# A change to a kernel

A Trainium2 kernel in Tile. Each change is traced through the code before it is run; then its result is given, and at the end why.

## The reference

~~~python
import numpy as np
import jax
import jax.numpy as jnp
def _softmax(x, axis=-1):
    return jax.nn.softmax(x, axis=axis)
def _gelu(x):
    return jax.nn.gelu(x, approximate=True)
def _silu(x):
    return jax.nn.silu(x)
def _sigmoid(x):
    return jax.nn.sigmoid(x)
def _layernorm(x, axis=-1, eps=1e-05):
    m = jnp.mean(x, axis=axis, keepdims=True)
    v = jnp.var(x, axis=axis, keepdims=True)
    return (x - m) / jnp.sqrt(v + eps)
def _scatter_add(tgt, idx, src, axis=0):
    return tgt.at[idx].add(src)
def _segment_sum(src, seg, n):
    return jax.ops.segment_sum(src, seg, n)
kernel_name = 'mk_recurrent_d1_jaxref_r4_19e06c'
def setup_inputs(seed: int=0):
    np.random.seed(seed)
    _w = jnp.asarray
    def _L0_attn_setup():
        import jax, jax.numpy as jnp
        import numpy as np
        EMBED_DIM = 256
        NUM_HEADS = 16
        CONTEXT = 250
        MAX_PERIOD = 10000.0
        HEAD_DIM = EMBED_DIM // NUM_HEADS
        def _apply_rope(q, k):
            B, H, T, D = q.shape
            ds = jnp.arange(D // 2, dtype=jnp.float32)
            freqs = jnp.exp(ds * (-np.log(MAX_PERIOD) * 2.0 / D))
            ts = jnp.arange(T, dtype=jnp.float32)
            ang = ts[:, None] * freqs[None, :]
            cos = jnp.cos(ang)
            sin = jnp.sin(ang)
            def rot(x):
                xr = x.reshape(B, H, T, D // 2, 2)
                xa, xb = (xr[..., 0], xr[..., 1])
                ya = xa * cos - xb * sin
                yb = xa * sin + xb * cos
                return jnp.stack([ya, yb], axis=-1).reshape(B, H, T, D)
            return (rot(q), rot(k))
        key = jax.random.key(seed)
        k1, k2, k3 = jax.random.split(key, 3)
        B, T = (2, 512)
        query = jax.random.normal(k1, (B, T, EMBED_DIM), jnp.float32)
        in_proj_w = jax.random.normal(k2, (3 * EMBED_DIM, EMBED_DIM), jnp.float32) * EMBED_DIM ** (-0.5)
        out_proj_w = jax.random.normal(k3, (EMBED_DIM, EMBED_DIM), jnp.float32) * EMBED_DIM ** (-0.5)
        return {'query': query, 'in_proj_w': in_proj_w, 'out_proj_w': out_proj_w}
    _L0_attn_in = _L0_attn_setup()
    def _L0_ffn_setup():
        import jax, jax.numpy as jnp
        import numpy as np
        import math
        D_IN = 256
        FEATURES = (1024, 1024, 256)
        BATCH, SEQ = (8, 512)
        def _conn_dense(kernel_bool, x):
            w = jnp.where(kernel_bool, jnp.float32(1.0), jnp.float32(-1.0))
            return x @ w
        key = jax.random.key(seed)
        kx, kk0, kk1, kk2 = jax.random.split(key, 4)
        x = jax.random.normal(kx, (BATCH, SEQ, D_IN), dtype=jnp.float32)
        k0 = jax.random.randint(kk0, (2 * D_IN, FEATURES[0]), 0, 2).astype(jnp.bool_)
        k1 = jax.random.randint(kk1, (FEATURES[0], FEATURES[1]), 0, 2).astype(jnp.bool_)
        k2 = jax.random.randint(kk2, (FEATURES[1], FEATURES[2]), 0, 2).astype(jnp.bool_)
        s0 = jnp.asarray(1.0 / math.sqrt(2 * D_IN), dtype=jnp.float32)
        s1 = jnp.asarray(1.0 / math.sqrt(FEATURES[0]), dtype=jnp.float32)
        s2 = jnp.asarray(1.0 / math.sqrt(FEATURES[1]), dtype=jnp.float32)
        return {'x': x, 'k0': k0, 'k1': k1, 'k2': k2, 's0': s0, 's1': s1, 's2': s2}
    _L0_ffn_in = _L0_ffn_setup()
    _d = {'L0_attn_query': _L0_attn_in['query'], 'L0_attn_in_proj_w': _L0_attn_in['in_proj_w'], 'L0_attn_out_proj_w': _L0_attn_in['out_proj_w'], 'L0_ffn_k0': _L0_ffn_in['k0'], 'L0_ffn_k1': _L0_ffn_in['k1'], 'L0_ffn_k2': _L0_ffn_in['k2'], 'L0_ffn_s0': _L0_ffn_in['s0'], 'L0_ffn_s1': _L0_ffn_in['s1'], 'L0_ffn_s2': _L0_ffn_in['s2']}
    _x0 = _d['L0_attn_query']
    _d['L0_attn_query'] = jax.random.normal(jax.random.fold_in(jax.random.key(seed), 1), (8, 512, 256), dtype=_x0.dtype)
    del _x0
    return _d
def reference(L0_attn_query, L0_attn_in_proj_w, L0_attn_out_proj_w, L0_ffn_k0, L0_ffn_k1, L0_ffn_k2, L0_ffn_s0, L0_ffn_s1, L0_ffn_s2):
    def _L0_attn_ref(query, in_proj_w, out_proj_w):
        import jax, jax.numpy as jnp
        import numpy as np
        EMBED_DIM = 256
        NUM_HEADS = 16
        CONTEXT = 250
        MAX_PERIOD = 10000.0
        HEAD_DIM = EMBED_DIM // NUM_HEADS
        def _apply_rope(q, k):
            B, H, T, D = q.shape
            ds = jnp.arange(D // 2, dtype=jnp.float32)
            freqs = jnp.exp(ds * (-np.log(MAX_PERIOD) * 2.0 / D))
            ts = jnp.arange(T, dtype=jnp.float32)
            ang = ts[:, None] * freqs[None, :]
            cos = jnp.cos(ang)
            sin = jnp.sin(ang)
            def rot(x):
                xr = x.reshape(B, H, T, D // 2, 2)
                xa, xb = (xr[..., 0], xr[..., 1])
                ya = xa * cos - xb * sin
                yb = xa * sin + xb * cos
                return jnp.stack([ya, yb], axis=-1).reshape(B, H, T, D)
            return (rot(q), rot(k))
        B, T, E = query.shape
        H, D = (NUM_HEADS, HEAD_DIM)
        proj = query @ in_proj_w.T
        qkv = proj.reshape(B, T, 3, H, D)
        q = jnp.transpose(qkv[:, :, 0], (0, 2, 1, 3))
        k = jnp.transpose(qkv[:, :, 1], (0, 2, 1, 3))
        v = jnp.transpose(qkv[:, :, 2], (0, 2, 1, 3))
        q, k = _apply_rope(q, k)
        pos = jnp.arange(T)
        delta = pos[:, None] - pos[None, :]
        mask = (delta >= 0) & (delta < CONTEXT)
        scores = jnp.einsum('bhtd,bhsd->bhts', q, k) * D ** (-0.5)
        scores = jnp.where(mask[None, None, :, :], scores, jnp.finfo(scores.dtype).min)
        attn = jax.nn.softmax(scores, axis=-1)
        x = jnp.einsum('bhts,bhsd->bhtd', attn, v)
        x = jnp.transpose(x, (0, 2, 1, 3)).reshape(B, T, E)
        return x @ out_proj_w.T
    def _L0_ffn_ref(x, k0, k1, k2, s0, s1, s2):
        import jax, jax.numpy as jnp
        import numpy as np
        import math
        D_IN = 256
        FEATURES = (1024, 1024, 256)
        BATCH, SEQ = (8, 512)
        def _conn_dense(kernel_bool, x):
            w = jnp.where(kernel_bool, jnp.float32(1.0), jnp.float32(-1.0))
            return x @ w
        h = jnp.concatenate([x, -x], axis=-1)
        h = s0 * _conn_dense(k0, h)
        h = jax.nn.relu(h) * 2
        h = s1 * _conn_dense(k1, h)
        h = jax.nn.relu(h) * 2
        h = s2 * _conn_dense(k2, h)
        return h
    x = L0_attn_query
    xn = _layernorm(x, axis=-1)
    s = _L0_attn_ref(xn, L0_attn_in_proj_w, L0_attn_out_proj_w)
    g = _silu(_L0_ffn_ref(xn, L0_ffn_k0, L0_ffn_k1, L0_ffn_k2, L0_ffn_s0, L0_ffn_s1, L0_ffn_s2))
    x = x + s * g
    return x
~~~

## The kernel

This version passes the check below.

~~~python
import heapq
import itertools
from contextlib import ExitStack
import concourse.bass as bass
import concourse.tile as tile
from concourse import mybir
from concourse.bass import ds, ts
from concourse.masks import make_identity
from concourse._compat import with_exitstack
F32 = mybir.dt.float32
F32R = mybir.dt.float32r
U8 = mybir.dt.uint8
AF = mybir.ActivationFunctionType
ALU = mybir.AluOpType
HEADS = 16
CONTEXT = 250
MAX_PERIOD = 10000.0
EPS = 1e-5
MASKED = -1e30
LEAST, MOST = 1e-20, 1e30
@with_exitstack
def tile_attention_times_gated_ffn(
    ctx: ExitStack,
    tc: tile.TileContext,
    x: bass.AP,
    w_qkv: bass.AP,
    w_o: bass.AP,
    k0: bass.AP,
    k1: bass.AP,
    k2: bass.AP,
    s: bass.AP,
    rope: bass.AP,
    out: bass.AP,
):
    nc = tc.nc
    P = 128
    B, T, E = x.shape
    H = HEADS
    D = E // H
    NT = T // P
    EC = E // P
    F0, F1 = k0.shape[1], k1.shape[1]
    NF0, NF1 = F0 // P, F1 // P
    SEEN = (CONTEXT + P) // 2 * 2
    WIN = 3 * P
    NG = H // 4
    assert CONTEXT <= 2 * P and D == 16 and EC == 2 and NT == 4 and NG == 4
    const = ctx.enter_context(tc.tile_pool(name="const", bufs=1))
    xpool = ctx.enter_context(tc.tile_pool(name="xpool", bufs=3))
    one = ctx.enter_context(tc.tile_pool(name="one", bufs=1))
    stacks = ctx.enter_context(tc.tile_pool(name="stacks", bufs=2))
    turned = ctx.enter_context(tc.tile_pool(name="turned", bufs=1))
    work = ctx.enter_context(tc.tile_pool(name="work", bufs=2))
    small = ctx.enter_context(tc.tile_pool(name="small", bufs=4))
    hpool = ctx.enter_context(tc.tile_pool(name="hpool", bufs=1))
    dram = ctx.enter_context(tc.tile_pool(name="dram", bufs=2, space=bass.MemoryType.DRAM))
    PSUM = bass.MemoryType.PSUM
    ps_s = ctx.enter_context(tc.tile_pool(name="ps_s", bufs=2, space=PSUM))
    ps_o = ctx.enter_context(tc.tile_pool(name="ps_o", bufs=1, space=PSUM))
    ps_m = ctx.enter_context(tc.tile_pool(name="ps_m", bufs=3, space=PSUM))
    xs = {}
    def load_x(b, t):
        xs[b, t] = xpool.tile([P, E], F32, tag=f"x{t}", name=f"x_{b}_{t}")
        nc.sync.dma_start(xs[b, t], x[b, ts(t, P), :])
    raw = ctx.enter_context(ExitStack())
    raw_pool = raw.enter_context(tc.tile_pool(name="raw", bufs=1))
    s_sb = const.tile([P, 3], F32, name="s_sb")
    wqkv_sb = const.tile([P, EC, 3 * E], F32, name="wqkv_sb")
    wo_sb = const.tile([P, EC, E], F32, name="wo_sb")
    rope_sb = const.tile([P, 2, T], F32, name="rope_sb")
    kb0 = raw_pool.tile([P, 2 * EC, F0], U8, name="kb0")
    kb1 = raw_pool.tile([P, NF0, F1], U8, name="kb1")
    kb2 = raw_pool.tile([P, NF1, E], U8, name="kb2")
    nc.scalar.dma_start(s_sb, s.partition_broadcast(P))
    nc.scalar.dma_start(kb0, k0.rearrange("(c p) f -> p c f", p=P))
    for t in range(NT):
        load_x(0, t)
    nc.scalar.dma_start(wqkv_sb, w_qkv.rearrange("(c p) f -> p c f", p=P))
    nc.sync.dma_start(rope_sb, rope.rearrange("i p t -> p i t"))
    nc.sync.dma_start(kb1, k1.rearrange("(c p) f -> p c f", p=P))
    nc.sync.dma_start(kb2, k2.rearrange("(c p) f -> p c f", p=P))
    nc.sync.dma_start(wo_sb, w_o.rearrange("(c p) f -> p c f", p=P))
    ident = const.tile([P, P], F32, name="ident")
    make_identity(nc, ident)
    ones = const.tile([P, 1], F32, name="ones")
    nc.gpsimd.memset(ones, 1.0)
    minus_half = const.tile([P, NT], F32, name="minus_half")
    nc.gpsimd.memset(minus_half, -0.5)
    v_pads = []
    for i in range(2):
        vp = const.tile([P, NT, H * (D + 1) + D], F32, name=f"v_pad{i}")
        nc.gpsimd.memset(vp, 1.0)
        v_pads.append(vp)
    counts = const.tile([P, B], F32, name="counts")
    w0_sb = const.tile([P, EC, F0], F32R, name="w0_sb")
    w1_sb = const.tile([P, NF0, F1], F32R, name="w1_sb")
    w2_sb = const.tile([P, NF1, E], F32R, name="w2_sb")
    sgn = const.tile([P, 3], F32, name="sgn")
    sgn2 = const.tile([P, 3], F32, name="sgn2")
    sgnn = const.tile([P, 3], F32, name="sgnn")
    scales = const.tile([P, 2], F32, name="scales")
    def signs():
        nc.vector.tensor_scalar(sgn2, s_sb, 0.0, None, ALU.is_gt)
        nc.vector.tensor_scalar(sgnn, s_sb, 0.0, None, ALU.is_lt)
        nc.vector.tensor_tensor(sgn, sgn2, sgnn, ALU.subtract)
        nc.vector.tensor_scalar(sgn2, sgn, 2.0, None, ALU.mult)
        nc.vector.tensor_scalar(sgnn, sgn, -1.0, None, ALU.mult)
    def make_w0(c):
        nc.vector.tensor_tensor(w0_sb[:, c], kb0[:, c], kb0[:, EC + c], ALU.subtract)
    def make_w1(c, engine):
        if engine is nc.scalar:
            nc.scalar.activation(
                w1_sb[:, c], kb1[:, c], AF.Identity, bias=sgnn[:, 1:2], scale=sgn2[:, 1:2]
            )
        else:
            engine.tensor_scalar(
                w1_sb[:, c], kb1[:, c], sgn2[:, 1:2], sgnn[:, 1:2], ALU.mult, ALU.add
            )
    def make_w2():
        nc.gpsimd.tensor_scalar(w2_sb, kb2, 2.0, -1.0, ALU.mult, ALU.add)
        mag = small.tile([P, 3], F32, tag="mag", name="mag")
        nc.vector.tensor_tensor(mag, s_sb, sgn, ALU.mult)
        nc.vector.tensor_scalar(
            mag[:, 0:1], mag[:, 0:1], 8.0, mag[:, 1:2], ALU.mult, ALU.mult
        )
        nc.vector.tensor_tensor(scales[:, 0:1], mag[:, 0:1], s_sb[:, 2:3], ALU.mult)
        nc.vector.tensor_scalar(scales[:, 1:2], scales[:, 0:1], -1.0, None, ALU.mult)
    SEQ = 42.0
    L1, L2, L3 = 0.87, 3.45, 1.87
    states = {}
    def run(pieces):
        clock, count_, due = 0.0, itertools.count(), []
        def follow(at, more):
            for delay, f in more if isinstance(more, list) else ():
                heapq.heappush(due, (at + delay, next(count_), f))
        for _, cost, f in sorted(pieces, key=lambda piece: piece[0]):
            while due and due[0][0] <= clock:
                at, _, g = heapq.heappop(due)
                follow(at, g())
            more = f()
            clock += cost
            follow(clock, more)
        while due:
            at, _, g = heapq.heappop(due)
            follow(at, g())
    def stats(b):
        st = states[b] = {"v": v_pads[b % 2]}
        mv = small.tile([P, NT, 2], F32, tag="mv", name=f"mv_{b}")
        rstd = small.tile([P, NT], F32, tag="rstd", name=f"rstd_{b}")
        for t in range(NT):
            bn = small.tile([P, 6], F32, tag="bn", name=f"bn_{b}_{t}")
            nc.vector.bn_stats(bn, xs[b, t])
            nc.vector.bn_aggr(mv[:, t, :], bn)
        nc.vector.tensor_scalar(rstd, mv[:, :, 1], EPS, None, ALU.add)
        nc.gpsimd.tensor_tensor(rstd, rstd, minus_half, ALU.pow)
        st["mv"], st["rstd"] = mv, rstd
    def norm(b, t):
        st = states[b]
        xn = st["xn", t] = work.tile([P, E], F32, tag="xn", name=f"xn_{b}_{t}")
        nc.vector.tensor_scalar(
            xn, xs[b, t], st["mv"][:, t, 0:1], st["rstd"][:, t : t + 1],
            ALU.subtract, ALU.mult,
        )
    def turn_x(b, t):
        st = states[b]
        xn = st.pop(("xn", t))
        if t == 0:
            st["xT"] = one.tile([P, EC, T], F32, tag="xT", name=f"xT_{b}")
            for p in "hl":
                st["x" + p] = one.tile([P, EC, T], F32R, tag="x" + p, name=f"x{p}_{b}")
        pt = ps_m.tile([P, EC, P], F32, tag="mm", name=f"xnT_ps_{b}_{t}")
        for c in range(EC):
            nc.tensor.transpose(pt[:, c, :], xn[:, ts(c, P)], ident)
        hi, lo = (st["x" + p][:, :, ts(t, P)] for p in "hl")
        def parts_():
            nc.scalar.mul(hi, pt, sgn[:, 0:1])
            nc.vector.tensor_copy(st["xT"][:, :, ts(t, P)], pt)
        def low():
            nc.vector.scalar_tensor_tensor(
                lo, pt, sgn[:, 0:1], hi.bitcast(F32), ALU.mult, ALU.subtract
            )
        return [(0.0, parts_), (0.5, low)]
    def project_v(b, t):
        st = states[b]
        v = ps_m.tile([P, H, D], F32, tag="mm", name=f"v_ps_{b}_{t}")
        for c in range(EC):
            nc.tensor.matmul(
                v.rearrange("p h d -> p (h d)"),
                st["xT"][:, c, ts(t, P)],
                wqkv_sb[:, c, 2 * E :],
                start=(c == 0),
                stop=(c == EC - 1),
            )
        vs = st["v"][:, t, : H * (D + 1)].rearrange("p (h d) -> p h d", d=D + 1)
        return [(0.0, lambda: nc.scalar.copy(vs[:, :, 0:D], v))]
    def project(b, what, part):
        st = states[b]
        col = E * "qk".index(what) + P * "ab".index(part)
        ps = ps_m.tile([P, T], F32, tag="mm", name=f"{what}{part}_ps_{b}")
        for c in range(EC):
            nc.tensor.matmul(
                ps, wqkv_sb[:, c, ds(col, P)], st["xT"][:, c, :],
                start=(c == 0), stop=(c == EC - 1),
            )
        m = turned.tile(
            [P, 2, T], F32, tag=f"m{part}", name=f"m_{what}{part}_{b}",
            bufs=2 if part == "a" else 1,
        )
        st[what, part] = m
        def times(i):
            nc.vector.tensor_tensor(
                m[:, i], ps, rope_sb[:, i if part == "a" else 1 - i], ALU.mult
            )
        def both():
            times(0)
            times(1)
            if part == "b":
                return [
                    (1.4, lambda: rotate(b, what)),
                    (4.0, lambda: split_hi(b, what)),
                    (5.1, lambda: split_lo(b, what)),
                ]
        return [(0.0, both)]
    def rotate(b, what):
        st = states[b]
        m, n = st[what, "a"], st.pop((what, "b"))
        for i, op in enumerate((ALU.subtract, ALU.add)):
            nc.gpsimd.tensor_tensor(m[:, i], m[:, i], n[:, i], op)
    def to_dram(b, what, part, tile_):
        st = states[b]
        for turn in range(2 if what == "q" else 1):
            if part == 0:
                st["dram", what, turn] = dram.tile(
                    [P, 4, T], F32, tag=f"{what}{turn}", name=f"d{what}{turn}_{b}"
                )
            nc.sync.dma_start(
                st["dram", what, turn][:, ds(2 * (part ^ turn), 2), :], tile_.bitcast(F32)
            )
    def split_hi(b, what):
        st = states[b]
        hi = st["hi"] = turned.tile([P, 2, T], F32R, tag="hi", name=f"{what}h_{b}")
        nc.scalar.copy(hi, st[what, "a"])
        to_dram(b, what, 0, hi)
    def split_lo(b, what):
        st = states[b]
        m = st.pop((what, "a"))
        lo = m.bitcast(F32R)
        nc.vector.tensor_tensor(lo, m, st["hi"].bitcast(F32), ALU.subtract)
        to_dram(b, what, 1, lo)
    def stack(b, g):
        st = states[b]
        for what in ("k0", "q0", "q1"):
            t = stacks.tile([P, T], F32R, tag=what, name=f"{what}_{b}_{g}")
            rows = st["dram", what[0], int(what[1])][32 * g : 32 * g + 32]
            nc.sync.dma_start(t.bitcast(F32), rows.rearrange("p n t -> (p n) t"))
            st[what, g] = t
    def prepare(b):
        if b == 0:
            at = dict(stats=-40, norm=-38, x=-36, k=0, q=3, v=9)
            dx, dp, dv = 1.0, 1.5, 1.5
        else:
            at = dict(stats=9, norm=13.5, x=15, k=21, q=24, v=28)
            dx, dp, dv = 1.3, 1.5, 1.6
            at = {n: SEQ * (b - 1) + f for n, f in at.items()}
        out = [(at["stats"], 0, lambda: stats(b))]
        for t in range(NT):
            out += [
                (at["norm"] + dx * t, 0, lambda t=t: norm(b, t)),
                (at["x"] + dx * t, 0.25, lambda t=t: turn_x(b, t)),
                (at["v"] + dv * t, 0.87, lambda t=t: project_v(b, t)),
            ]
        for what in "kq":
            out += [
                (at[what], 1.75, lambda w=what: project(b, w, "a")),
                (at[what] + dp, 1.75, lambda w=what: project(b, w, "b")),
            ]
        return out
    def layer(b, name, src, w, f, part=0, parts_=1):
        st = states[b]
        nc_in = w.shape[1]
        if f == 0:
            for p in "hl":
                st[name + p] = hpool.tile(
                    [P, NF0, T], F32R, tag=f"{name}{p}", name=f"{name}{p}_{b}"
                )
        if part == 0:
            st["h"] = ps_m.tile([P, T], F32, tag="mm", name=f"h_ps_{b}_{f}")
        ph = st["h"]
        for c in range(nc_in * part // parts_, nc_in * (part + 1) // parts_):
            for i, p in enumerate("hl"):
                nc.tensor.matmul(
                    ph, w[:, c, ts(f, P)], st[src + p][:, c, :],
                    start=(c == 0 and i == 0), stop=(c == nc_in - 1 and i == 1),
                )
        if part + 1 < parts_:
            return
        hi, lo = (st[name + p][:, f, :] for p in "hl")
        def low():
            nc.vector.scalar_tensor_tensor(
                lo, ph, 0.0, hi.bitcast(F32), ALU.max, ALU.subtract
            )
        return [(0.0, lambda: nc.scalar.activation(hi, ph, AF.Relu)), (0.6 if f + 1 < NF0 else 0.0, low)]
    def last(b, t, at_once):
        st = states[b]
        pz = ps_m.tile([P, E], F32, tag="mm", name=f"z_ps_{b}_{t}")
        for c in range(NF1):
            for i, p in enumerate("hl"):
                nc.tensor.matmul(
                    pz, st["h2" + p][:, c, ts(t, P)], w2_sb[:, c, :],
                    start=(c == 0 and i == 0), stop=(c == NF1 - 1 and i == 1),
                )
        gate = st["gate", t] = one.tile([P, E], F32, tag=f"gate{t}", name=f"gate_{b}_{t}")
        den = st["den", t] = one.tile([P, E], F32, tag=f"den{t}", name=f"den_{b}_{t}")
        def ends():
            nc.scalar.activation(den, pz, AF.Exp, scale=scales[:, 1:2])
            nc.vector.tensor_scalar(gate, pz, scales[:, 0:1], None, ALU.mult)
        def add():
            nc.gpsimd.tensor_scalar(den, den, 1.0, None, ALU.add)
            return [(0.9, lambda: gate_ready(b, t))] if at_once else None
        return [(0.0, ends), (0.5, add)]
    def gate_ready(b, t):
        st = states[b]
        gate, den = st["gate", t], st.pop(("den", t))
        nc.vector.reciprocal(den, den)
        return [(1.8, lambda: nc.gpsimd.tensor_tensor(gate, gate, den, ALU.mult))]
    def last_at(b, t):
        return SEQ * (b + 1) + (2 * L1 * (t + 1) + L3 * t if b + 1 < B else L3 * t)
    def late(b, t):
        return SEQ * (b + 1) + (31.0 + 3.5 * t if b + 2 < B else 18.0 + 2.5 * t)
    def finish_ffn(b, t, at_once):
        out = [(last_at(b, t), L3, lambda: last(b, t, at_once))]
        if not at_once:
            out.append((late(b, t) - 3.5, 0, lambda: gate_ready(b, t)))
        return out
    def ffn(b):
        now = SEQ * b + (NT * L3 if b == 0 else 0)
        out = []
        for f in range(NF0):
            out.append((now, L1, lambda f=f: layer(b, "h1", "x", w0_sb, f)))
            now += L1
            if f % 2 and b > 0:
                now += L3
        for f in range(NF1):
            for i in range(2):
                out.append(
                    (now, L2 / 2, lambda f=f, i=i: layer(b, "h2", "h1", w1_sb, f, i, 2))
                )
                now += L2 / 2
        return out
    seen = [min(SEEN, T - j * P) for j in range(NT)]
    parts = [[(0, 0)], [(1, 0)], [(2, 0), (3, seen[2])]]
    assert seen[2] + seen[3] == WIN and seen[2] == 2 * P
    steps = [(g, i) for g in range(NG) for i in range(len(parts))]
    pending = []
    def scores(b, g, i):
        st = states[b]
        n = sum(seen[j] for j, _ in parts[i])
        p = probs.tile([P, 4, WIN], F32, tag="p", name=f"p_{b}_{g}_{i}")
        sc = [
            ps_s.tile([P, 2, T], F32, tag="sc", name=f"sc_{b}_{g}_{i}_{half}")
            for half in range(2)
        ]
        for j, off in parts[i]:
            for turn in range(2):
                for r in range(4):
                    row = slice(32 * r, 32 * r + 32)
                    nc.tensor.matmul(
                        sc[r // 2][:, r % 2, ds(off, seen[j])],
                        st["k0", g][row, ts(j, P)],
                        st[f"q{turn}", g][row, ds(j * P, seen[j])],
                        start=(turn == 0),
                        stop=(turn == 1),
                        skip_group_check=True,
                    )
        def exps():
            for half in range(2):
                nc.scalar.activation(
                    p[:, 2 * half : 2 * half + 2, :n], sc[half][:, :, :n], AF.Exp,
                    scale=D ** -0.5,
                )
            return [(1.6, lambda: mask(i, p))]
        return p, exps
    def mask(i, p):
        for j, off in parts[i]:
            block = p[:, :, ds(off, P)]
            nc.gpsimd.affine_select(
                out=block, in_=block, compare_op=ALU.is_ge, fill=0.0,
                base=0, pattern=[[0, 4], [1, P]], channel_multiplier=-1,
            )
            if seen[j] > CONTEXT:
                block = p[:, :, ds(off + CONTEXT, seen[j] - CONTEXT)]
                nc.gpsimd.affine_select(
                    out=block, in_=block, compare_op=ALU.is_ge,
                    fill=0.0, base=-1, pattern=[[0, 4], [-1, seen[j] - CONTEXT]],
                    channel_multiplier=1,
                )
    def values(b, g, i, p):
        st = states[b]
        if i == 0:
            st["po"] = ps_o.tile([P, T], F32, tag="po", name=f"po_{b}_{g}")
        po = st["po"]
        for j, off in parts[i]:
            for r in range(4):
                nc.tensor.matmul(
                    po[32 * r : 32 * r + 32, ds(j * P, seen[j])],
                    st["v"][:, j, ds((4 * g + r) * (D + 1), 2 * D)],
                    p[:, r, ds(off, seen[j])],
                    start=(j == 0),
                    stop=(j == NT - 1),
                    skip_group_check=True,
                )
        if i + 1 == len(parts):
            keep(b, g, po)
    def keep(b, g, po):
        oT = outs.tile([P, T], F32, tag=f"oT{g}", name=f"oT_{b}_{g}")
        nc.scalar.copy(oT, po)
        states[b]["oT", g] = oT
    def flush():
        if pending:
            values(*pending.pop())
    def step(b, g, i):
        p, exps = scores(b, g, i)
        had = len(pending)
        flush()
        pending.append((b, g, i, p))
        return [(-0.7 if had else 0.0, exps)]
    def attention(b, among):
        first, end = SEQ * b + (17.5 if b == 0 else 0.0), ends_at(b)
        inside = sorted((at, cost) for at, cost, _ in among if first <= at < end)
        whole = sum(cost for _, cost in inside)
        times, done = [], 0.0
        for at, cost in inside:
            if len(times) < len(steps) and done * len(steps) >= whole * len(times):
                times.append(at - 0.01)
            done += cost
        out = []
        for n, (g, i) in enumerate(steps):
            out.append((times[n], 1.25, lambda g=g, i=i: step(b, g, i)))
            if i == 0:
                before = times[n - 3] + 0.01 if g else first - (10.0 if b else 2.0)
                out.append((before, 0, lambda g=g: stack(b, g)))
        if b + 1 == B:
            out.append((end, 0.7, flush))
        return out
    def ends_at(b):
        return SEQ * b + (29.0 if b + 1 == B else SEQ)
    def normalise(b, t):
        st = states[b]
        pn = ps_m.tile([P, H, 2 * D], F32, tag="mm", name=f"o_ps_{b}_{t}")
        for g in range(NG):
            nc.tensor.transpose(
                pn[:, 4 * g : 4 * g + 4, :].rearrange("p h d -> p (h d)"),
                st["oT", g][:, ts(t, P)],
                ident,
            )
        if t == 0:
            st["inverse"] = small.tile([P, NT, H], F32, tag="inverse", name=f"inverse_{b}")
        rs = st["inverse"][:, t, :].rearrange("p (h one) -> p h one", one=1)
        o = work.tile([P, H, D], F32, tag="xn", name=f"o_{b}_{t}")
        st["o", t] = o.rearrange("p h d -> p (h d)")
        def divide():
            nc.vector.reciprocal(rs, pn[:, :, D : D + 1])
            nc.vector.tensor_tensor(
                o, pn[:, :, 0:D], rs.to_broadcast([P, H, D]), ALU.mult
            )
        return [(0.0, divide)]
    def turn_o(b, t):
        st = states[b]
        o = st.pop(("o", t))
        pn = ps_m.tile([P, EC, P], F32, tag="mm", name=f"on_ps_{b}_{t}")
        for c in range(EC):
            nc.tensor.transpose(pn[:, c, :], o[:, ts(c, P)], ident)
        if t == 0:
            st["onT"] = one.tile([P, EC, T], F32, tag="onT", name=f"onT_{b}")
        return [
            (0.0, lambda: nc.vector.tensor_copy(st["onT"][:, :, ts(t, P)], pn))
        ]
    def project_o(b, t):
        st = states[b]
        pp = ps_m.tile([P, E], F32, tag="mm", name=f"att_ps_{b}_{t}")
        for c in range(EC):
            nc.tensor.matmul(
                pp, st["onT"][:, c, ts(t, P)], wo_sb[:, c, :],
                start=(c == 0), stop=(c == EC - 1),
            )
        def product():
            y = st["gate", t]
            nc.vector.tensor_tensor(y, pp, y, ALU.mult)
            return [(0.5, store)]
        def store():
            y = st.pop(("gate", t))
            nc.gpsimd.tensor_tensor(y, y, xs[b, t], ALU.add)
            nc.sync.dma_start(out[b, ts(t, P), :], y)
        return [(0.0 if b + 1 < B else 2.5, product)]
    def count(b):
        inverse = states[b]["inverse"].rearrange("p t h -> p (t h)")
        inside = small.tile([P, NT * H], F32, tag="inside", name=f"inside_{b}")
        nc.vector.tensor_scalar(inside, inverse, 1 / MOST, None, ALU.is_ge)
        nc.vector.scalar_tensor_tensor(
            inside, inverse, 1 / LEAST, inside, ALU.is_le, ALU.mult,
            accum_out=counts[:, b : b + 1],
        )
    def finish(b, first):
        out = []
        for t in range(NT):
            t0 = first + 2.2 * t
            t2 = late(b, t) if b + 1 < B else last_at(b, t + 1) + 0.1
            out += [
                (t0, 0.45, lambda t=t: normalise(b, t)),
                (t0 + 3.3, 0.25, lambda t=t: turn_o(b, t)),
                (t2, 0.87, lambda t=t: project_o(b, t)),
            ]
        out.append((first + 2.2 * NT, 0, lambda: count(b)))
        return out
    probs = outs = None
    def swap():
        nonlocal probs, outs
        raw.close()
        probs = ctx.enter_context(tc.tile_pool(name="probs", bufs=2))
        outs = ctx.enter_context(tc.tile_pool(name="outs", bufs=1))
    everything = [(-41, 0, signs), (-12, 0, make_w2), (-5, 0, swap)]
    for c in range(EC):
        everything.append((-39 + 0.1 * c, 0, lambda c=c: make_w0(c)))
    for c in range(NF0):
        everything.append(
            (-20 + c, 0, lambda c=c: make_w1(c, nc.gpsimd if c % 2 else nc.scalar))
        )
    for b in range(B):
        everything += prepare(b) + ffn(b)
        for t in range(NT):
            everything += finish_ffn(b, t, b + 1 == B)
            if b + 1 < B:
                at = SEQ * b + 1.5 if b else 2.0
                everything.append((at + t, 0, lambda b=b, t=t: load_x(b + 1, t)))
        everything += finish(b, ends_at(b) + 1.2)
    for b in range(B):
        everything += attention(b, everything)
    ET = mybir.EngineType
    with tc.manual_schedule(engines={ET.PE, ET.DVE, ET.Activation, ET.Pool, ET.SP}):
        run(everything)
    total = ps_m.tile([1, B], F32, tag="mm", name="total")
    nc.tensor.matmul(total, ones, counts, start=True, stop=True)
    found_f = small.tile([1, 1], F32, tag="found", name="found_f")
    nc.vector.tensor_reduce(found_f, total, mybir.AxisListType.X, ALU.add)
    whole = small.tile([1, 1], mybir.dt.int32, tag="whole", name="whole")
    nc.vector.tensor_copy(whole, found_f)
    n_rows = P * B * NT * H
    found = nc.values_load(whole[0:1, 0:1], min_val=0, max_val=n_rows)
    def shifted(b, g, t, r, po):
        st = states[b]
        row = slice(32 * r, 32 * r + 32)
        j0 = max(0, t - 2)
        n = (t + 1 - j0) * P
        h = 4 * g + r
        sc = ps_s.tile([P, 2, T], F32, tag="sc", name=f"f_sc_{b}_{t}_{h}")
        for turn in range(2):
            nc.tensor.matmul(
                sc[:, 0, :n],
                st[f"q{turn}", g][row, ts(t, P)],
                st["k0", g][row, ds(j0 * P, n)],
                start=(turn == 0),
                stop=(turn == 1),
            )
        p = probs.tile([P, 4, WIN], F32, tag="p", name=f"f_p_{b}_{t}_{h}")
        x_, e, eT = p[:, 0, :n], p[:, 1, :n], p[:, 2, :]
        nc.scalar.copy(x_, sc[:, 0, :n])
        off = (t - j0) * P
        nc.gpsimd.affine_select(
            out=x_, in_=x_, compare_op=ALU.is_ge, fill=MASKED,
            base=off, pattern=[[-1, n]], channel_multiplier=1,
        )
        nc.gpsimd.affine_select(
            out=x_, in_=x_, compare_op=ALU.is_ge, fill=MASKED,
            base=CONTEXT - 1 - off, pattern=[[1, n]], channel_multiplier=-1,
        )
        top = small.tile([P, 1], F32, tag="top", name=f"f_top_{b}_{t}_{h}")
        nc.vector.tensor_reduce(top, x_, mybir.AxisListType.X, ALU.max)
        nc.vector.tensor_scalar(x_, x_, top, None, ALU.subtract)
        nc.scalar.activation(e, x_, AF.Exp, scale=D ** -0.5)
        pt = ps_s.tile([P, 2, T], F32, tag="sc", name=f"f_pt_{b}_{t}_{h}")
        for j in range(n // P):
            nc.tensor.transpose(pt[:, 0, ts(j, P)], e[:, ts(j, P)], ident)
        nc.scalar.copy(eT[:, :n], pt[:, 0, :n])
        for j in range(n // P):
            nc.tensor.matmul(
                po[32 * r : 32 * r + 32, ts(t, P)],
                st["v"][:, j0 + j, ds(h * (D + 1), 2 * D)],
                eT[:, ts(j, P)],
                start=(j == 0),
                stop=(j == n // P - 1),
            )
    with tc.If(found < n_rows):
        for b in range(B):
            for t in range(NT):
                load_x(b, t)
            run(prepare(b))
            run(ffn(b))
            for t in range(NT):
                run(finish_ffn(b, t, True))
            for g in range(NG):
                stack(b, g)
                po = ps_o.tile([P, T], F32, tag="po", name=f"f_po_{b}_{g}")
                for t in range(NT):
                    for r in range(4):
                        shifted(b, g, t, r, po)
                keep(b, g, po)
            run(finish(b, 0))
def _rope(t, d):
    import numpy as np
    i = np.arange(d // 2, dtype=np.float32)
    freqs = np.exp(i * np.float32(-np.log(MAX_PERIOD) * 2.0 / d)).astype(np.float32)
    ang = np.arange(t, dtype=np.float32)[:, None] * freqs[None, :]
    both = np.stack([np.cos(ang).T, np.sin(ang).T])
    return np.tile(both, (1, HEADS, 1)).astype(np.float32)
def kernel(**inputs):
    import numpy as np
    import concourse.bacc as bacc
    from concourse.bass_utils import run_bass_kernel_spmd
    given = {k: np.asarray(v) for k, v in inputs.items()}
    x = given["L0_attn_query"]
    B, T, E = x.shape
    D = E // HEADS
    pairs = np.arange(E).reshape(HEADS, D // 2, 2).transpose(2, 0, 1).reshape(-1)
    order = np.concatenate([pairs, E + pairs, 2 * E + np.arange(E)])
    laid_out = {
        "x": x,
        "w_qkv": given["L0_attn_in_proj_w"][order].T,
        "w_o": given["L0_attn_out_proj_w"].T,
        "k0": given["L0_ffn_k0"],
        "k1": given["L0_ffn_k1"],
        "k2": given["L0_ffn_k2"],
        "s": np.stack([given[f"L0_ffn_s{i}"].reshape(()) for i in range(3)]),
        "rope": _rope(T, D),
    }
    nc = bacc.Bacc(
        "TRN2", target_bir_lowering=False, num_devices=1, dynamic_dma_scratch_size=1024
    )
    arrays, args = {}, []
    for name, a in laid_out.items():
        a = np.ascontiguousarray(a)
        arrays[f"in_{name}_dram"] = a
        args.append(
            nc.dram_tensor(
                f"in_{name}_dram", a.shape, mybir.dt.from_np(a.dtype), kind="ExternalInput"
            ).ap()
        )
    args.append(nc.dram_tensor("out_dram", (B, T, E), F32, kind="ExternalOutput").ap())
    with tile.TileContext(nc) as tc:
        tile_attention_times_gated_ffn(tc, *args)
    r = run_bass_kernel_spmd(nc, [arrays], core_ids=[0])
    return r.results[0]["out_dram"]
~~~

## The check

Each version is built for the chip and then run in the instruction-level simulator with its race detector on. The run must end, and the outputs must be finite and agree with the reference within bounds. A version can fail by a data race, a semaphore race, a deadlock, NaN or inf, wrong values, a read of memory that it has not written, or a refusal by the build. The simulator fills memory that was never written with NaN and refuses most reads of bytes that still belong to an earlier tile. Tile gives a tile its slot at its first write; tiles of one tag take their slots in the order in which the code first writes them, while other ready work may be reordered; a deadlock over slots is found when the kernel is built.

## Change 1, to the kernel above

~~~diff
--- before.py
+++ after.py
@@ -46,7 +46,7 @@
     NG = H // 4
     assert CONTEXT <= 2 * P and D == 16 and EC == 2 and NT == 4 and NG == 4
     const = ctx.enter_context(tc.tile_pool(name="const", bufs=1))
-    xpool = ctx.enter_context(tc.tile_pool(name="xpool", bufs=3))
+    xpool = ctx.enter_context(tc.tile_pool(name="xpool", bufs=1))
     one = ctx.enter_context(tc.tile_pool(name="one", bufs=1))
     stacks = ctx.enter_context(tc.tile_pool(name="stacks", bufs=2))
     turned = ctx.enter_context(tc.tile_pool(name="turned", bufs=1))
@@ -64,14 +64,15 @@
         nc.sync.dma_start(xs[b, t], x[b, ts(t, P), :])
     raw = ctx.enter_context(ExitStack())
     raw_pool = raw.enter_context(tc.tile_pool(name="raw", bufs=1))
-    s_sb = const.tile([P, 3], F32, name="s_sb")
+    s_sb = const.tile([P, 5], F32, name="s_sb")
+    first_half, second_half = s_sb[:, 3:4], s_sb[:, 4:5]
     wqkv_sb = const.tile([P, EC, 3 * E], F32, name="wqkv_sb")
     wo_sb = const.tile([P, EC, E], F32, name="wo_sb")
     rope_sb = const.tile([P, 2, T], F32, name="rope_sb")
     kb0 = raw_pool.tile([P, 2 * EC, F0], U8, name="kb0")
     kb1 = raw_pool.tile([P, NF0, F1], U8, name="kb1")
     kb2 = raw_pool.tile([P, NF1, E], U8, name="kb2")
-    nc.scalar.dma_start(s_sb, s.partition_broadcast(P))
+    nc.scalar.dma_start(s_sb, s)
     nc.scalar.dma_start(kb0, k0.rearrange("(c p) f -> p c f", p=P))
     for t in range(NT):
         load_x(0, t)
@@ -88,10 +89,10 @@
     nc.gpsimd.memset(minus_half, -0.5)
     v_pads = []
     for i in range(2):
-        vp = const.tile([P, NT, H * (D + 1) + D], F32, name=f"v_pad{i}")
+        vp = const.tile([P, NT, H // 2, 3, D], F32, name=f"v_pad{i}")
         nc.gpsimd.memset(vp, 1.0)
         v_pads.append(vp)
-    counts = const.tile([P, B], F32, name="counts")
+    counts = const.tile([P, 2 * B], F32, name="counts")
     w0_sb = const.tile([P, EC, F0], F32R, name="w0_sb")
     w1_sb = const.tile([P, NF0, F1], F32R, name="w1_sb")
     w2_sb = const.tile([P, NF1, E], F32R, name="w2_sb")
@@ -100,8 +101,8 @@
     sgnn = const.tile([P, 3], F32, name="sgnn")
     scales = const.tile([P, 2], F32, name="scales")
     def signs():
-        nc.vector.tensor_scalar(sgn2, s_sb, 0.0, None, ALU.is_gt)
-        nc.vector.tensor_scalar(sgnn, s_sb, 0.0, None, ALU.is_lt)
+        nc.vector.tensor_scalar(sgn2, s_sb[:, 0:3], 0.0, None, ALU.is_gt)
+        nc.vector.tensor_scalar(sgnn, s_sb[:, 0:3], 0.0, None, ALU.is_lt)
         nc.vector.tensor_tensor(sgn, sgn2, sgnn, ALU.subtract)
         nc.vector.tensor_scalar(sgn2, sgn, 2.0, None, ALU.mult)
         nc.vector.tensor_scalar(sgnn, sgn, -1.0, None, ALU.mult)
@@ -119,7 +120,7 @@
     def make_w2():
         nc.gpsimd.tensor_scalar(w2_sb, kb2, 2.0, -1.0, ALU.mult, ALU.add)
         mag = small.tile([P, 3], F32, tag="mag", name="mag")
-        nc.vector.tensor_tensor(mag, s_sb, sgn, ALU.mult)
+        nc.vector.tensor_tensor(mag, s_sb[:, 0:3], sgn, ALU.mult)
         nc.vector.tensor_scalar(
             mag[:, 0:1], mag[:, 0:1], 8.0, mag[:, 1:2], ALU.mult, ALU.mult
         )
@@ -182,17 +183,16 @@
         return [(0.0, parts_), (0.5, low)]
     def project_v(b, t):
         st = states[b]
-        v = ps_m.tile([P, H, D], F32, tag="mm", name=f"v_ps_{b}_{t}")
+        v = ps_m.tile([P, H // 2, 2, D], F32, tag="mm", name=f"v_ps_{b}_{t}")
         for c in range(EC):
             nc.tensor.matmul(
-                v.rearrange("p h d -> p (h d)"),
+                v.rearrange("p n s d -> p (n s d)"),
                 st["xT"][:, c, ts(t, P)],
                 wqkv_sb[:, c, 2 * E :],
                 start=(c == 0),
                 stop=(c == EC - 1),
             )
-        vs = st["v"][:, t, : H * (D + 1)].rearrange("p (h d) -> p h d", d=D + 1)
-        return [(0.0, lambda: nc.scalar.copy(vs[:, :, 0:D], v))]
+        return [(0.0, lambda: nc.scalar.copy(st["v"][:, t, :, 0:3:2, :], v))]
     def project(b, what, part):
         st = states[b]
         col = E * "qk".index(what) + P * "ab".index(part)
@@ -394,6 +394,9 @@
                     fill=0.0, base=-1, pattern=[[0, 4], [-1, seen[j] - CONTEXT]],
                     channel_multiplier=1,
                 )
+    def v_columns(v, j, g, r):
+        of_pair = v[:, j, 4 * (g // 2) + r].rearrange("p three d -> p (three d)")
+        return of_pair[:, ds(D * (g % 2), 2 * D)]
     def values(b, g, i, p):
         st = states[b]
         if i == 0:
@@ -403,27 +406,35 @@
             for r in range(4):
                 nc.tensor.matmul(
                     po[32 * r : 32 * r + 32, ds(j * P, seen[j])],
-                    st["v"][:, j, ds((4 * g + r) * (D + 1), 2 * D)],
+                    v_columns(st["v"], j, g, r),
                     p[:, r, ds(off, seen[j])],
                     start=(j == 0),
                     stop=(j == NT - 1),
                     skip_group_check=True,
                 )
         if i + 1 == len(parts):
-            keep(b, g, po)
+            return [(0.0, lambda: keep(b, g, po))]
     def keep(b, g, po):
-        oT = outs.tile([P, T], F32, tag=f"oT{g}", name=f"oT_{b}_{g}")
-        nc.scalar.copy(oT, po)
-        states[b]["oT", g] = oT
+        st = states[b]
+        if g % 2 == 0:
+            for name, rows in (("V", first_half), ("S", second_half)):
+                tile_ = st[name, g // 2] = outs.tile(
+                    [P, T], F32, tag=f"{name}{g // 2}", name=f"{name}_{b}_{g}",
+                    bufs=2 if name == "V" else 1,
+                )
+                nc.scalar.mul(tile_, po, rows)
+        else:
+            for name, rows in (("V", second_half), ("S", first_half)):
+                tile_ = st[name, g // 2]
+                nc.vector.scalar_tensor_tensor(tile_, po, rows, tile_, ALU.mult, ALU.add)
     def flush():
-        if pending:
-            values(*pending.pop())
+        return values(*pending.pop()) if pending else None
     def step(b, g, i):
         p, exps = scores(b, g, i)
         had = len(pending)
-        flush()
+        more = flush() or []
         pending.append((b, g, i, p))
-        return [(-0.7 if had else 0.0, exps)]
+        return [(-0.7 if had else 0.0, exps)] + more
     def attention(b, among):
         first, end = SEQ * b + (17.5 if b == 0 else 0.0), ends_at(b)
         inside = sorted((at, cost) for at, cost, _ in among if first <= at < end)
@@ -444,73 +455,56 @@
         return out
     def ends_at(b):
         return SEQ * b + (29.0 if b + 1 == B else SEQ)
-    def normalise(b, t):
-        st = states[b]
-        pn = ps_m.tile([P, H, 2 * D], F32, tag="mm", name=f"o_ps_{b}_{t}")
-        for g in range(NG):
-            nc.tensor.transpose(
-                pn[:, 4 * g : 4 * g + 4, :].rearrange("p h d -> p (h d)"),
-                st["oT", g][:, ts(t, P)],
-                ident,
-            )
-        if t == 0:
-            st["inverse"] = small.tile([P, NT, H], F32, tag="inverse", name=f"inverse_{b}")
-        rs = st["inverse"][:, t, :].rearrange("p (h one) -> p h one", one=1)
-        o = work.tile([P, H, D], F32, tag="xn", name=f"o_{b}_{t}")
-        st["o", t] = o.rearrange("p h d -> p (h d)")
-        def divide():
-            nc.vector.reciprocal(rs, pn[:, :, D : D + 1])
-            nc.vector.tensor_tensor(
-                o, pn[:, :, 0:D], rs.to_broadcast([P, H, D]), ALU.mult
-            )
-        return [(0.0, divide)]
-    def turn_o(b, t):
-        st = states[b]
-        o = st.pop(("o", t))
-        pn = ps_m.tile([P, EC, P], F32, tag="mm", name=f"on_ps_{b}_{t}")
-        for c in range(EC):
-            nc.tensor.transpose(pn[:, c, :], o[:, ts(c, P)], ident)
-        if t == 0:
-            st["onT"] = one.tile([P, EC, T], F32, tag="onT", name=f"onT_{b}")
-        return [
-            (0.0, lambda: nc.vector.tensor_copy(st["onT"][:, :, ts(t, P)], pn))
-        ]
+    def invert(b, pair, n):
+        part = states[b]["S", pair][:, ts(n, T // 4)]
+        nc.vector.reciprocal(part, part)
+    def divide(b, pair):
+        st = states[b]
+        V, S = st["V", pair], st["S", pair]
+        R = outs.tile([P, T], F32, tag="R", name=f"R_{b}_{pair}")
+        nc.vector.stream_shuffle(R, S, [(n + D) % 32 for n in range(32)])
+        def product():
+            nc.gpsimd.tensor_tensor(V, V, R, ALU.mult)
+            nc.gpsimd.tensor_scalar(R, S, 1 / MOST, None, ALU.is_ge)
+            return [(3.2, count)]
+        def count():
+            n = 2 * b + pair
+            nc.vector.scalar_tensor_tensor(
+                R, S, 1 / LEAST, R, ALU.is_le, ALU.mult, accum_out=counts[:, n : n + 1]
+            )
+        return [(0.7, product)]
     def project_o(b, t):
         st = states[b]
         pp = ps_m.tile([P, E], F32, tag="mm", name=f"att_ps_{b}_{t}")
         for c in range(EC):
             nc.tensor.matmul(
-                pp, st["onT"][:, c, ts(t, P)], wo_sb[:, c, :],
+                pp, st["V", c][:, ts(t, P)], wo_sb[:, c, :],
                 start=(c == 0), stop=(c == EC - 1),
             )
+        xr = work.tile([P, E], F32, tag="xr", name=f"xr_{b}_{t}")
+        nc.sync.dma_start(xr, x[b, ts(t, P), :])
         def product():
             y = st["gate", t]
             nc.vector.tensor_tensor(y, pp, y, ALU.mult)
             return [(0.5, store)]
         def store():
             y = st.pop(("gate", t))
-            nc.gpsimd.tensor_tensor(y, y, xs[b, t], ALU.add)
+            nc.gpsimd.tensor_tensor(y, y, xr, ALU.add)
             nc.sync.dma_start(out[b, ts(t, P), :], y)
         return [(0.0 if b + 1 < B else 2.5, product)]
-    def count(b):
-        inverse = states[b]["inverse"].rearrange("p t h -> p (t h)")
-        inside = small.tile([P, NT * H], F32, tag="inside", name=f"inside_{b}")
-        nc.vector.tensor_scalar(inside, inverse, 1 / MOST, None, ALU.is_ge)
-        nc.vector.scalar_tensor_tensor(
-            inside, inverse, 1 / LEAST, inside, ALU.is_le, ALU.mult,
-            accum_out=counts[:, b : b + 1],
-        )
-    def finish(b, first):
+    def finish(b):
         out = []
         for t in range(NT):
-            t0 = first + 2.2 * t
-            t2 = late(b, t) if b + 1 < B else last_at(b, t + 1) + 0.1
-            out += [
-                (t0, 0.45, lambda t=t: normalise(b, t)),
-                (t0 + 3.3, 0.25, lambda t=t: turn_o(b, t)),
-                (t2, 0.87, lambda t=t: project_o(b, t)),
-            ]
-        out.append((first + 2.2 * NT, 0, lambda: count(b)))
+            at = late(b, t) if b + 1 < B else last_at(b, t + 1) + 0.1
+            out.append((at, 0.87, lambda t=t: project_o(b, t)))
+        for pair in range(2):
+            if b + 1 < B:
+                first, d = (SEQ * b + 29.0, 2.0) if pair == 0 else (SEQ * (b + 1) + 4.2, 2.0)
+            else:
+                first, d = SEQ * b + (16.0 if pair == 0 else 29.8), 1.5
+            for n in range(4):
+                out.append((first + d * n, 0, lambda p=pair, n=n: invert(b, p, n)))
+            out.append((first + d * 4, 0, lambda p=pair: divide(b, p)))
         return out
     probs = outs = None
     def swap():
@@ -532,19 +526,19 @@
             if b + 1 < B:
                 at = SEQ * b + 1.5 if b else 2.0
                 everything.append((at + t, 0, lambda b=b, t=t: load_x(b + 1, t)))
-        everything += finish(b, ends_at(b) + 1.2)
+        everything += finish(b)
     for b in range(B):
         everything += attention(b, everything)
     ET = mybir.EngineType
     with tc.manual_schedule(engines={ET.PE, ET.DVE, ET.Activation, ET.Pool, ET.SP}):
         run(everything)
-    total = ps_m.tile([1, B], F32, tag="mm", name="total")
+    total = ps_m.tile([1, 2 * B], F32, tag="mm", name="total")
     nc.tensor.matmul(total, ones, counts, start=True, stop=True)
     found_f = small.tile([1, 1], F32, tag="found", name="found_f")
     nc.vector.tensor_reduce(found_f, total, mybir.AxisListType.X, ALU.add)
     whole = small.tile([1, 1], mybir.dt.int32, tag="whole", name="whole")
     nc.vector.tensor_copy(whole, found_f)
-    n_rows = P * B * NT * H
+    n_rows = P * 2 * B * T
     found = nc.values_load(whole[0:1, 0:1], min_val=0, max_val=n_rows)
     def shifted(b, g, t, r, po):
         st = states[b]
@@ -584,7 +578,7 @@
         for j in range(n // P):
             nc.tensor.matmul(
                 po[32 * r : 32 * r + 32, ts(t, P)],
-                st["v"][:, j0 + j, ds(h * (D + 1), 2 * D)],
+                v_columns(st["v"], j0 + j, g, r),
                 eT[:, ts(j, P)],
                 start=(j == 0),
                 stop=(j == n // P - 1),
@@ -604,7 +598,7 @@
                     for r in range(4):
                         shifted(b, g, t, r, po)
                 keep(b, g, po)
-            run(finish(b, 0))
+            run(finish(b))
 def _rope(t, d):
     import numpy as np
     i = np.arange(d // 2, dtype=np.float32)
@@ -621,15 +615,20 @@
     B, T, E = x.shape
     D = E // HEADS
     pairs = np.arange(E).reshape(HEADS, D // 2, 2).transpose(2, 0, 1).reshape(-1)
-    order = np.concatenate([pairs, E + pairs, 2 * E + np.arange(E)])
+    by_place = np.arange(E).reshape(2, 2, 4, D).transpose(0, 2, 1, 3).reshape(-1)
+    order = np.concatenate([pairs, E + pairs, 2 * E + by_place])
+    scales = [given[f"L0_ffn_s{i}"].reshape(()) for i in range(3)]
+    s = np.tile(np.array(scales + [0, 0], np.float32), (128, 1))
+    s[:, 3] = np.arange(128) % 32 < D
+    s[:, 4] = 1 - s[:, 3]
     laid_out = {
         "x": x,
         "w_qkv": given["L0_attn_in_proj_w"][order].T,
-        "w_o": given["L0_attn_out_proj_w"].T,
+        "w_o": given["L0_attn_out_proj_w"].T[by_place],
         "k0": given["L0_ffn_k0"],
         "k1": given["L0_ffn_k1"],
         "k2": given["L0_ffn_k2"],
-        "s": np.stack([given[f"L0_ffn_s{i}"].reshape(()) for i in range(3)]),
+        "s": s,
         "rope": _rope(T, D),
     }
     nc = bacc.Bacc(
~~~

### Trace

1. Hunks in order.
- `xpool` goes from 3 slots to 1 per tag `x{t}`.
- `s_sb` becomes `[P,5]`, filled by a full DMA; columns 3 and 4 become the row masks `first_half` and `second_half`.
- `v_pad` becomes `[P,NT,8,3,16]`; `counts` becomes `[P,2*B]`; `signs` and `make_w2` slice `s_sb[:,0:3]`.
- `project_v` writes places 0 and 2 of the three; `v_columns` picks 32 columns of the 48.
- `keep` builds `V` (bufs 2) and `S` (bufs 1) per pair of groups; it now runs as a follow-up of `values`.
- `normalise` and `turn_o` go; `invert`, `divide` (tag `R`), `product` and `count` come.
- `project_o` reads `V`, and reloads x into `xr` (pool `work`, 2 slots).
- `finish` gets new times; `n_rows` becomes P·2·B·T; the host side reorders V columns and rows of `w_o`.

2. `xpool` with one slot. `load_x(b+1,t)` is keyed `SEQ*b+1.5+t` (2.0+t for b=0). The last readers of `xs[b,t]` are `stats(b)` and `norm(b,t)`, keyed at most SEQ(b-1)+17.4 (or -35 for b=0). `store` no longer reads `xs`. The reload therefore follows its readers, and `stats(b+1)` at SEQ·b+9 follows the loads at up to SEQ·b+5.5. Closed by `nc.gpsimd.tensor_tensor(y, y, xr, ALU.add)`.

3. Masks and operand shapes. `s[:, 3] = np.arange(128) % 32 < D` gives 1 on rows 0..15 of each quadrant, and column 4 the complement. The host array is `[128,5]`, matching `s_sb`. All 128 rows arrive by DMA before use. Closed.

4. V layout. Group g, row r has pair g//2 and index 4*(g//2)+r. For even g, `ds(0,32)` covers [v, ones]; for odd g, `ds(16,32)` covers [ones, v]. `by_place` reshapes heads as (pair, parity, r, D) and transposes to (pair, r, parity, D), so place 0 holds the even group's head and place 2 the odd one's. `po` rows for even g are values in rows 0..15 and sums in 16..31; for odd g the reverse. `V` row order is (pair, r, parity, D), which is how `w_o` rows are permuted. The middle ones survive because the copy writes only `0:3:2`. Arithmetic agrees.

5. `S` after both keeps. The even group writes `po*second_half`, leaving exact zeros in rows 0..15 of each quadrant. The odd group adds `po*first_half`. Only then is every row a positive sum. `stream_shuffle` by 16 within 32 rows brings 1/sum to the value rows. Thus `invert` is right only if it comes after `keep` of the odd group. The question is whether the emission order guarantees that.

6. The order comes from `run`: pieces are sorted by key and follow-ups are emitted once the clock reaches them. `values(b,1,2)` is step 5's work, flushed in step 6, `(2,0)`; `keep(b,1)` follows with delay 0.0. So pair 0's first `invert` must be keyed after `times[6]`.

7. b = 0: first 17.5, end 42. Costs inside: 14 halves of `h2` at 1.725 (24.15), two `turn_x` (0.5), four `project` (7.0), four `project_v` (3.48); total 35.13, a twelfth 2.9275. The pieces walk as times[0]=17.59, [1]=20.99, [2]=22.49, [3]=23.055, [4]=24.78, [5]=26.505, [6]=27.99 (done 17.85 against 17.565). `invert(0,0,0)` is at 29.0. It holds by about one unit.

8. Middle b, such as 3: the window is 42 long and starts at SEQ·b, with work spread over the whole of it, so step 6 falls near its middle, ahead of SEQ·b+29. Pair 1's `invert` at SEQ(b+1)+4.2 follows the first step of b+1, keyed about SEQ(b+1)-0.01, which flushes the last values. Both close.

9. b = 7: first 294, end 323, and `first, d = SEQ * b + (16.0 if pair == 0 else 29.8), 1.5`, so `invert(7,0,0)` is at offset 16.0. Pieces inside, by offset:
- `h1`, 0.87 each, at 0, 0.87, 3.61, 4.48, 7.22, 8.09, 10.83, 11.70 (6.96);
- `last(6,t)`, 1.87 each, at 1.74, 5.35, 8.96, 12.57 (7.48);
- `h2` halves, 1.725 each, from 14.44, nine before 29 (15.525);
- `project_o(6,t)`, 0.87 each, at 18, 20.5, 23, 25.5 (3.48).
Total 33.445; step 6 needs done ≥ 33.445·6/12 = 16.72.

10. Work done when the item at 16.0 is reached: 6.96 + 7.48 + 1.725 = 16.165, below 16.72. The half at 16.165 sees the same 16.165 and does not qualify; it raises done to 17.89. The next item is the zero-cost `gate_ready` at 17.0, so times[6] = 16.99. Earlier: [3]=8.19, [4]=11.69, [5]=14.43. `keep(7,0)` thus follows step 3 at 8.19, and `S` pair 0 exists at 16.0 without the odd group's part.

11. Consequence. At offset 16.0 `nc.vector.reciprocal(part, part)` runs on `S[:, 0:128]`, where rows 0..15 of every quadrant are `po*0` = 0. The reciprocal is inf. Later `keep(7,1)` does `po*first_half + inf`, which stays inf. The slices n=1..3, at 17.5 and on, come after the keep. The order is fixed: reciprocal and `scalar_tensor_tensor` are both on the Vector engine under `manual_schedule`, and dependencies follow traced order. It is no race; it is the wrong program order, and certain.

12. Further path. `divide(7,0)` shuffles inf into `R`; `V*R` is ±inf in the value rows of group 1 for tokens 0..127, and the `project_o(7,0)` matmul mixes those into inf or NaN. `count` finds `S` above 1/LEAST, so `found < n_rows` and the `If` branch runs, rewriting the output.

13. Fallback. `run(finish(b))` starts at clock 0; `invert` and `divide` cost 0, and `product` is due at 0.7. `project_o(b,0)` is emitted at clock 0, before `V` is multiplied by `R`; only later t see the division. So even the rescue path yields wrong rows 0..127 of each batch: a second fault, met later.

14. `xr` slots at the tail. For b=7, `project_o(3)` is emitted before `store(1)`, since 5.48 is below 5.74 measured from the end of `project_o(0)`. The SP queue then waits on `store(1)`'s Pool add, which needs nothing queued behind that DMA on SP. No cycle.

15. Space per partition: `xpool` -8 KiB, `onT` -4, `xr` +2, `outs` +6, `v_pad` +3; no growth. `R`, `S` and `V` are SBUF, so the Pool operands are legal; the Trainium skill's PSUM page bars GpSimd from PSUM only.

16. Weighing: the certain first fault is the reciprocal of zero rows in batch 7, pair 0, slice 0, giving inf on the way. If that were tolerated, the fallback's misordered `project_o(b,0)` would give wrong values. The forecast is inf or NaN first, with wrong values as the next candidate.

Verdict before the run: it produces NaN or inf (chance of passing: 4 in 100).

### Result

The version produced NaN or inf.

~~~text
NonfiniteError: S_7_0_5913 has 8192 nonfinite elements, 12.5%
~~~

## Trying a fix

Steps 9 to 11 found it: `S_7_0` is the `S` tile of batch 7, pair 0, and its 8192 nonfinite elements are 16 rows in each of four quadrants times 128 columns, 12.5% of 128 by 512. The repair keys `invert(7,0,0)` after `times[6]`; step 13's early `project_o` is mended too.

~~~diff
--- before.py
+++ after.py
@@ -502,5 +502,5 @@
                 first, d = (SEQ * b + 29.0, 2.0) if pair == 0 else (SEQ * (b + 1) + 4.2, 2.0)
             else:
-                first, d = SEQ * b + (16.0 if pair == 0 else 29.8), 1.5
+                first, d = SEQ * b + (18.0 if pair == 0 else 29.8), 1.5
             for n in range(4):
                 out.append((first + d * n, 0, lambda p=pair, n=n: invert(b, p, n)))
@@ -599,5 +599,8 @@
                         shifted(b, g, t, r, po)
                 keep(b, g, po)
-            run(finish(b))
+            pieces = finish(b)
+            run(pieces[NT : NT + 5])
+            run(pieces[NT + 5 :])
+            run(pieces[:NT])
 def _rope(t, d):
     import numpy as np
~~~

Step 6 stays at 16.99, set by the `gate_ready` at 17.0, and its `keep` is emitted before the piece at 18.0. The division then falls at 24.0, long before pair 1's at 35.8 needs the single `R` slot. All twelve step times still exist. The fallback now drains each pair's product and count before `project_o`. The remaining risk is a slot deadlock in the reordered fallback or a fault hidden in the tail. Chance of passing: 87 in 100.

The patched version passed the check.

The pass confirms that the inf came from the early `invert` of batch 7; the patched version was not run on a chip. The patch cures that fault by program order. Chaining `invert` to the odd branch of `keep` would not depend on a margin of 1.01. The fallback hunk is unproven: no run tested it alone or shows that branch taken.

## Why change 1 failed

The rule is program order: a reader that needs finished bytes must be traced after the last partial write to those bytes, so `invert` must come after both halves of `keep`. Before the change, `normalise` divided after the attention window's end, so every sum was whole.

The order is fixed in the program, so a chip would also invert too early (not run); the later sum would be wrong whatever the reciprocal of zero is.

The trace in hindsight. The forecast of inf or NaN was right. Steps 10 and 11 decided it, and their numbers recount the same.

Step 2 has one false number: loads "at up to SEQ·b+5.5"; 1.5+3 gives 4.5, and 5.0 for batch 0. Its conclusion stands.

Step 8 left the middle batch uncounted; for b = 3 the total is 57.0 and half is reached near 24, below 29. The patched version's pass fits steps 3, 4, 14 and 15, and supports the layout and the tail's slots. Step 13 recounts correctly, but no run shows it.

To carry over. When a change replaces a producer's one write by several partial writes and schedules a consumer by a fixed time, compute the traced position of the last write for every special case, the last batch's shorter window included, or chain the consumer to that write. Check the fallback's use of the same timed list as well.
